# A change to a kernel

A Trainium2 kernel in raw Bass. Each change is traced through the code before it is run; then its result is given, and at the end why.

## The inputs

From the reference program:

~~~python
kernel_name = 'mk_perceiver_d4_seqx_r8_d1c990'
~~~

The reference program's inputs, by name, type and shape:

~~~text
x: float32 [1, 64, 256]
ctx_2048: float32 [1, 6272, 256]
mask_BxS2_ff1: float32 [1, 6272]
mask_BxSx4224_bf0: bool [1, 64, 528]
L0_xattn_Wq: float32 [256, 256]
L0_xattn_bq: float32 [256]
L0_xattn_Wk: float32 [256, 256]
L0_xattn_bk: float32 [256]
L0_xattn_Wv: float32 [256, 256]
L0_xattn_bv: float32 [256]
L0_xattn_Wqf: float32 [64, 16]
L0_xattn_Wkf: float32 [64, 16]
L0_xattn_Wo: float32 [256, 256]
L0_xattn_bo: float32 [256]
L0_attn_Wqkv: float32 [256, 768]
L0_attn_bqkv: float32 [768]
L0_attn_Wo: float32 [256, 256]
L0_attn_bo: float32 [256]
L0_ffn_router_weight: float32 [8, 256]
L0_ffn_sh_gate: float32 [1024, 256]
L0_ffn_sh_up: float32 [1024, 256]
L0_ffn_sh_down: float32 [256, 1024]
L0_ffn_r_gate: float32 [128, 256]
L0_ffn_r_up: float32 [128, 256]
L0_ffn_r_down: float32 [256, 128]
L1_xattn_Wq: float32 [256, 256]
L1_xattn_bq: float32 [256]
L1_xattn_Wkv: float32 [256, 512]
L1_xattn_bkv: float32 [512]
L1_xattn_Wp: float32 [256, 256]
L1_xattn_bp: float32 [256]
L1_attn_w_qkv: float32 [256, 768]
L1_attn_b_qkv: float32 [768]
L1_attn_w_out: float32 [256, 256]
L1_attn_b_out: float32 [256]
L1_ffn_gate_weight: float32 [8, 256]
L1_ffn_gate_lora_A: float32 [16, 256]
L1_ffn_gate_lora_B: float32 [8, 16]
L1_ffn_gate_up_proj: float32 [8, 256, 256]
L1_ffn_down_proj: float32 [8, 128, 256]
L1_ffn_gup_lora_A: float32 [8, 16, 256]
L1_ffn_gup_lora_B: float32 [8, 256, 16]
L1_ffn_down_lora_A: float32 [8, 16, 128]
L1_ffn_down_lora_B: float32 [8, 256, 16]
L2_xattn_ln_w: float32 [256]
L2_xattn_ln_b: float32 [256]
L2_xattn_wq: float32 [2048, 256]
L2_xattn_wq_scale: float32 []
L2_xattn_q_in_scale: float32 [256]
L2_xattn_wqx: float32 [2048, 256]
L2_xattn_wqx_scale: float32 []
L2_xattn_qx_in_scale: float32 [256]
L2_xattn_wk: float32 [1024, 256]
L2_xattn_wk_scale: float32 []
L2_xattn_k_in_scale: float32 [256]
L2_xattn_wv: float32 [1024, 256]
L2_xattn_wv_scale: float32 []
L2_xattn_v_in_scale: float32 [256]
L2_xattn_w_kv_x: float32 [2048, 256]
L2_xattn_qln_w: float32 [128]
L2_xattn_qln_b: float32 [128]
L2_xattn_kln_w: float32 [128]
L2_xattn_kln_b: float32 [128]
L2_xattn_qxln_w: float32 [128]
L2_xattn_qxln_b: float32 [128]
L2_xattn_kxln_w: float32 [128]
L2_xattn_kxln_b: float32 [128]
L2_xattn_wproj: float32 [256, 4096]
L2_xattn_proj_w_scale: float32 []
L2_xattn_proj_in_scale: float32 []
L2_xattn_proj_smooth: float32 [4096]
L2_attn_Wq: float32 [256, 256]
L2_attn_bq: float32 [256]
L2_attn_Wk: float32 [64, 256]
L2_attn_bk: float32 [64]
L2_attn_Wv: float32 [64, 256]
L2_attn_bv: float32 [64]
L2_attn_Wo: float32 [256, 256]
L2_attn_bo: float32 [256]
L2_ffn_ln1_w: float32 [256]
L2_ffn_ln2_w: float32 [256]
L2_ffn_Wq: float32 [256, 256]
L2_ffn_Wk: float32 [256, 256]
L2_ffn_Wv: float32 [256, 256]
L2_ffn_Wo: float32 [256, 256]
L2_ffn_A: float32 [256, 16]
L2_ffn_B: float32 [16, 1024]
L2_ffn_W_in_base: float32 [1024, 256]
L2_ffn_W_up_base: float32 [1024, 256]
L2_ffn_W_down: float32 [256, 1024]
L3_xattn_wq: float32 [256, 256]
L3_xattn_wk: float32 [256, 256]
L3_xattn_wv: float32 [256, 256]
L3_xattn_wo: float32 [256, 256]
L3_attn_Wq: float32 [256, 256]
L3_attn_bq: float32 [256]
L3_attn_Wk: float32 [256, 256]
L3_attn_bk: float32 [256]
L3_attn_Wv: float32 [256, 256]
L3_attn_bv: float32 [256]
L3_attn_convq_w: float32 [256, 1, 3]
L3_attn_convq_b: float32 [256]
L3_attn_convk_w: float32 [256, 1, 3]
L3_attn_convk_b: float32 [256]
L3_attn_ssm_kernel: float32 [256, 256]
L3_attn_D_skip: float32 [256]
L3_attn_Wo: float32 [256, 256]
L3_attn_bo: float32 [256]
L3_ffn_shared_w1: float32 [2, 256, 176]
L3_ffn_shared_b1: float32 [2, 176]
L3_ffn_shared_w2: float32 [2, 176, 256]
L3_ffn_shared_b2: float32 [2, 256]
L3_ffn_routed_w1: float32 [16, 256, 176]
L3_ffn_routed_b1: float32 [16, 176]
L3_ffn_routed_w2: float32 [16, 176, 256]
L3_ffn_routed_b2: float32 [16, 256]
L3_ffn_centroids: float32 [16, 256]
L3_ffn_bias: float32 [16]
~~~

## The kernel

This version passes the check below. Parts that the changes do not touch are left out, as marked.

~~~python
from contextlib import ExitStack
import numpy as np
import concourse.bass as bass
from concourse import mybir
ALU = mybir.AluOpType
ACT = mybir.ActivationFunctionType
AX = mybir.AxisListType.X
F32 = mybir.dt.float32
BF16 = mybir.dt.bfloat16
U32 = mybir.dt.uint32
T = 64
D = 256
# ... lines 13 to 249 left out
def perceiver(nc, io, first=0, last=11):
# ... lines 251 to 261 left out
    with ExitStack() as stack:
# ... lines 263 to 332 left out
        S = sb("S", [128, SK])
# ... lines 334 to 340 left out
        ps = stack.enter_context(nc.psum_tensor("ps", [128, 8, 512], F32))
        psf = ps[:, :, :].rearrange("p b n -> p (b n)")
        def bank(b, n=512, p=128):
# ... lines 344 to 381 left out
        def busy(pe, n, b):
            product = C("ident").bitcast(BF16)
            moving = consts[:, 0:256].bitcast(BF16)
            for _ in range(n):
                pe.matmul(ps[:, b, :], product[:, 0:128], moving, start=True, stop=True)
# ... lines 387 to 415 left out
        def norm_tensor(pe, n, src=xn):
            if transposed_no[n] == 0:
                pe.wait_ge(sem("constants_in"), 16)
            if n in BUSY_NORM:
                busy(pe, *BUSY_NORM[n])
# ... lines 421 to 439 left out
        def out_tensor(pe, s, src, w, piece=None):
            k = outs.index(s)
            if s in BUSY_OUT:
                busy(pe, *BUSY_OUT[s])
# ... lines 444 to 486 left out
        def mha_tensor(pe, s, n, meanwhile=None):
# ... lines 488 to 503 left out
            busy(pe, BUSY_MHA[s][0], 4)
# ... lines 505 to 508 left out
            busy(pe, BUSY_MHA[s][1], 4)
# ... lines 510 to 518 left out
            for c in range(2):
                if not meanwhile:
                    busy(pe, BUSY_MHA[s][2], 4)
# ... lines 522 to 534 left out
            if s in BUSY_OUT:
                busy(pe, *BUSY_OUT[s])
# ... lines 537 to 590 left out
                act.wait_ge(sem("mha_shifted"), 2 * u + c + 1)
                part = scores[:, mha_part(g, c), :]
                act.activation(part, part, ACT.Exp).then_inc(sem("mha_exp_ready"), 1)
            for c in range(2):
                act.wait_ge(sem("mha_probsT_psum"), 2 * u + c + 1)
                act.copy(probsT[:, g // 4 * c:g // 4 * (c + 1), :], cut(bank(m_probsT_bank[c], g // 4 * 128), g // 4, 2 * T))\
                   .then_inc(sem("mha_probsT_ready"), 1)
            out_scalar(act, s)
        def mha_pool(pool, s):
            pool.wait_ge(sem("norm_ready"), norm_no[s if s != 8 else 8.5] + 1)
            pool.memset(m_v, 0.0).then_inc(sem("mha_zeros"), 1)
        def self_attention(s, bias):
            def pe_(pe):
                norm_tensor(pe, s)
                mha_tensor(pe, s, s)
            def dve_(dve):
                norm_vector(dve, s)
                if s == 1:
                    quantise(dve, 3, 4)
                mha_vector(dve, s)
                if s == 1:
                    quantise(dve, 5)
                residual_vector(dve, s, bank(6, D, T), (sem("projected"), outs.index(s) + 1))
            def act_(act):
                norm_scalar(act, s)
                if s == 1:
                    narrow_values(act, 3, 4)
                mha_scalar(act, s)
                if s == 1:
                    narrow_values(act, 5)
            def pool_(pool):
                norm_pool(pool, s)
                mha_pool(pool, s)
                bias_pool(pool, s, bias)
            return pe_, dve_, act_, pool_
        STAGES = {1: self_attention(1, "a0_out"), 4: self_attention(4, "a1_out"), 7: self_attention(7, "a2_out")}
        def rows_of(c):
            return slice(T * c, T * c + T)
        def wide_product(pe, b, src, w, n):
            for k in range(KT):
                for c in range(2):
                    a = 2 * n * k + n * c
                    ins = pe.matmul(ps[rows_of(c), b, 0:n], src(k), w[:, a:a + n], start=k == 0, stop=k == KT - 1, skip_group_check=True)
            return ins
        def split_down(pe, b, src, w):
            for m in range(4):
                for c in range(2):
                    ins = pe.matmul(ps[rows_of(c), b, 0:D], src[:, m, T * c:T * c + T], w[:, (4 * c + m) * D:(4 * c + m + 1) * D],
                                    start=m == 0, stop=m == 3, skip_group_check=True)
            return ins
        def rank_vector(dve, s, n, top, earlier, greater, equal, chosen):
            other, own = spread(s, 1, n), spread(s, 2, n)
            link(dve, "dve", dve.tensor_tensor(greater, other, own, ALU.is_gt))
            link(dve, "dve", dve.tensor_tensor(equal, other, own, ALU.is_equal))
            link(dve, "dve", dve.tensor_tensor(equal, equal, cut(earlier[0:T, :], n, n), ALU.mult))
            link(dve, "dve", dve.tensor_tensor(greater, greater, equal, ALU.add))
            link(dve, "dve", dve.tensor_reduce(chosen, greater, AX, ALU.add))
            link(dve, "dve", dve.tensor_scalar(chosen, chosen, top - 0.5, None, ALU.is_lt))
        f0_act, f0_small = scratch(0, 512), scratch(512, 128, T)
        f0_h, f0_small_h = cut(scratch(1152, 8 * T), 4, 2 * T), scratch(1664, T)
        f0_l = scratch(1728, 8, T)
        f0_max, f0_sum, f0_weight = scratch(1736, 1, T), scratch(1737, 1, T), scratch(1738, 1, T)
        f0_exp, f0_chosen = scratch(1744, 8, T), scratch(1752, 8, T)
        f0_greater, f0_equal = cut(scratch(1760, 64, T), 8, 8), cut(scratch(1824, 64, T), 8, 8)
        f0_parts = ((f0_act, bank(0), bank(1)), (f0_small, ps[0:T, 4, 0:128], ps[0:T, 4, 128:256]))
        def f0_tensor(pe):
            norm_tensor(pe, 2)
            normT_here(pe, 2)
            for b, name in enumerate(("f0_gate", "f0_up")):
                weights_here(pe, name)
                wide_product(pe, b, lambda k: xnT[:, k, 0, :], W(name), 512).then_inc(sem("f0_part_psum"), 1)
            weights_here(pe, "f0_routed")
            w = W("f0_routed")
            for i in range(2):
                for k in range(KT):
                    ins = pe.matmul(ps[0:T, 4, 128 * i:128 * i + 128], xnT[:, k, 0, :], w[:, 256 * i + 128 * k:256 * i + 128 * k + 128],
                                    start=k == 0, stop=k == KT - 1)
            ins.then_inc(sem("f0_hidden_psum"), 1)
            for k in range(KT):
                ins = pe.matmul(ps[0:T, 7, 256:264], xnT[:, k, 0, :], w[:, 768 + 8 * k:776 + 8 * k], start=k == 0, stop=k == KT - 1)
# ... lines 671 to 682 stand in the diff
            pe.wait_ge(sem("f0_small_hT"), 1)
            pe.matmul(bank(5, D, T), f0_small_h, w[:, 512:768], start=True, stop=True).then_inc(sem("f0_out_psum"), 1)
            pe.wait_ge(sem("f0_out_psum"), since("f0_out_psum", 1))
            pe.sem_inc(weights_used, 2)
        def silu_vector(dve, act, g, u, done):
            link(dve, "dve", dve.scalar_tensor_tensor(act, act, 1.0, g, ALU.add, ALU.mult))
# ... lines 689 to 695 stand in the diff
                    dve.wait_ge(sem("f0_part_psum"), 2)
                silu_vector(dve, hidden, g, u, sem("f0_hidden"))
            dve.wait_ge(sem("f0_logits_psum"), since("f0_logits_psum", 1))
            link(dve, "dve", dve.tensor_copy(f0_l, ps[0:T, 7, 256:264]))
            link(dve, "dve", dve.tensor_reduce(f0_max, f0_l, AX, ALU.max))
            dve.tensor_scalar(f0_exp, f0_l, f0_max, None, ALU.subtract).then_inc(sem("f0_shifted"), 1)
            rank_vector(dve, f0_l, 8, 2, C("earlier8"), f0_greater, f0_equal, f0_chosen)
            dve.wait_ge(sem("f0_router_exp"), since("f0_router_exp", 1))
            link(dve, "dve", dve.tensor_tensor(f0_exp, f0_exp, f0_chosen, ALU.mult))
            link(dve, "dve", dve.tensor_reduce(f0_sum, f0_exp, AX, ALU.add))
# ... lines 706 to 711 stand in the diff
            link(dve, "dve", dve.scalar_tensor_tensor(x[:, :], bank(5, D, T), f0_weight, x[:, :], ALU.mult, ALU.add))
        def f0_scalar(act):
# ... lines 714 to 727 stand in the diff
        f1_down_a = x2_keys[:, :, :].rearrange("p a n -> p (a n)")
        f1_low = cut(scratch(1792, 8 * T), 8, T)
        f1_act = [scratch(3500 + 128 * i, 128) for i in range(2)]
        f1_h = cut(scratch(2560, 8 * T), 8, T)
        f1_router = cut(scratch(3072, 16), KT, 8)
        f1_p, f1_chosen = scratch(3088, 8, T), scratch(3096, 8, T)
        f1_max, f1_sum = scratch(3104, 1, T), scratch(3105, 1, T)
        f1_greater, f1_equal = cut(scratch(3112, 64, T), 8, 8), cut(scratch(3176, 64, T), 8, 8)
        f1_down_low = scratch(3240, 128, T)
        f1_down_lowT = scratch(3368, T)
        def f1_tensor(pe):
            weights_here(pe, "f1_gate")
            gate = W("f1_gate")
            for k in range(KT):
                ins = pe.matmul(ps[:, 0, 8 * k:8 * k + 8], gate[0:16, 16 + 128 * k:144 + 128 * k], gate[0:16, 272:280],
                                start=True, stop=True)
            ins.then_inc(sem("f1_delta_psum"), 1)
            norm_tensor(pe, 5)
            normT_here(pe, 5)
            pe.wait_ge(sem("f1_router_ready"), 1)
            pe.sem_inc(weights_used, 1)
            for k in range(KT):
                ins = pe.matmul(ps[0:T, 0, 32:40], xnT[:, k, 0, :], f1_router[:, k, :], start=k == 0, stop=k == KT - 1)
            ins.then_inc(sem("f1_logits_psum"), 1)
            pe.wait_ge(sem("f1_lora_copied"), 2)
            pe.sem_inc(weights_used, 1)
            for k in range(KT):
                ins = pe.matmul(ps[:, 1, 0:T], f1_up_a[:, 128 * k:128 * k + 128], xnT[:, k, 0, :], start=k == 0, stop=k == KT - 1)
            ins.then_inc(sem("f1_low_psum"), 1)
            pe.wait_ge(sem("f1_low_ready"), since("f1_low_ready", 1))
            def up(n):
                weights_here(pe, f"f1_experts{n}")
                if n >= 2:
                    pe.wait_ge(sem("f1_hidden"), since("f1_hidden", n - 1))
                out = [ps[rows_of(i), 2 + n % 2, 0:256] for i in range(2)]
                for k in range(KT):
                    for i in range(2):
                        a = 768 * i + 256 * k
                        pe.matmul(out[i], xnT[:, k, 0, :], W(f"f1_experts{n}")[:, a:a + 256], start=k == 0, stop=False, skip_group_check=True)
                for i in range(2):
                    ins = pe.matmul(out[i], f1_low[:, 2 * n + i, :], f1_up_b, start=False, stop=True, skip_group_check=True)
                ins.then_inc(sem("f1_gates_psum"), 1)
            def turn(n):
                pe.wait_ge(sem("f1_hidden"), since("f1_hidden", n + 1))
                if n >= 2:
                    pe.wait_ge(sem("f1_hT"), since("f1_hT", n - 1))
                pe.transpose(ps[:, 6 + n % 2, 0:2 * T], f1_act[n % 2], C("ident")).then_inc(sem("f1_hT_psum"), 1)
            def down(n):
                pe.wait_ge(sem("f1_hT"), since("f1_hT", n + 1))
                for i in range(2):
                    e = 2 * n + i
                    pe.matmul(ps[rows_of(i), 1, 128:256], f1_h[:, e, :], f1_down_a[:, 128 * e:128 * e + 128], start=n == 0, stop=n == 3,
                              skip_group_check=True)
                if n >= 2:
                    pe.wait_ge(sem("f1_added"), since("f1_added", n - 1))
                for i in range(2):
                    a = 768 * i + 512
                    ins = pe.matmul(ps[rows_of(i), 4 + n % 2, 0:D], f1_h[:, 2 * n + i, :], W(f"f1_experts{n}")[:, a:a + D],
                                    start=True, stop=True, skip_group_check=True)
                ins.then_inc(sem("f1_expert_psum"), 1)
                pe.wait_ge(sem("f1_expert_psum"), since("f1_expert_psum", n + 1))
                pe.sem_inc(weights_used, 1)
            up(0)
            for n in range(1, 4):
                up(n)
                turn(n - 1)
                if n >= 2:
                    down(n - 2)
            turn(3)
            down(2)
            down(3)
            pe.wait_ge(sem("f1_down_low_ready"), 1)
            pe.transpose(ps[:, 0, 64:64 + T], f1_down_low, C("ident")[0:T, 0:T]).then_inc(sem("f1_down_lowT_psum"), 1)
            pe.wait_ge(sem("f1_down_lowT_ready"), since("f1_down_lowT_ready", 1))
            pe.matmul(bank(6, D, T), f1_down_lowT, f1_down_b, start=True, stop=True).then_inc(sem("f1_lora_psum"), 1)
        def f1_vector(dve):
            weights_here(dve, "f1_gate")
            dve.wait_ge(sem("f1_delta_psum"), 1)
            dve.scalar_tensor_tensor(f1_router, cut(ps[:, 0, 0:16], KT, 8), 2.0, cut(W("f1_gate")[:, 0:16], KT, 8),
                                     ALU.mult, ALU.add).then_inc(sem("f1_router_ready"), 1)
# ... lines 808 to 878 left out
        def f2_tensor(pe):
# ... lines 880 to 887 left out
            busy(pe, 2, 3)
# ... lines 889 to 894 left out
            busy(pe, 2, 3)
# ... lines 896 to 900 left out
            busy(pe, 2, 3)
            pe.wait_ge(sem("f2_mod_ready"), since("f2_mod_ready", 1))
            pe.transpose(ps[0:16, 2, 0:T], f2_mod, C("ident")[0:T, 0:T]).then_inc(sem("f2_modT_psum"), 1)
            busy(pe, 2, 3)
# ... lines 905 to 910 left out
            busy(pe, 8, 7)
# ... lines 912 to 968 left out
        def a3_tensor(pe):
# ... lines 970 to 982 left out
            busy(pe, 4, 7)
# ... lines 984 to 991 left out
            busy(pe, 3, 7)
# ... lines 993 to 1001 left out
            busy(pe, 3, 7)
# ... lines 1003 to 1417 left out
        def quantise(dve, *parts):
            for part in parts:
                a, b = 6 * part, min(6 * part + 6, NT)
                if part >= 2:
                    dve.wait_ge(sem("values_narrowed"), part - 1)
                dve.tensor_tensor(cut(value_int16[part % 2][:, 0:(b - a) * D], b - a, D), vals[0:TILE, a:b, :],
                                  spread(value_inv, 1, b - a), ALU.mult).then_inc(sem("values_rounded"), 1)
        def narrow_values(act, *parts):
            for part in parts:
                a, b = 6 * part, min(6 * part + 6, NT)
                act.wait_ge(sem("values_rounded"), part + 1)
                act.copy(vals_int[:, a:b, :].rearrange("p n d -> p (n d)"), value_int16[part % 2][:, 0:(b - a) * D])\
                   .then_inc(sem("values_narrowed"), 1)
# ... lines 1431 to 1441 left out
        def x0_tensor(pe):
            busy(pe, 2, 3)
            norm_tensor(pe, 0)
            busy(pe, 2, 3)
# ... lines 1446 to 1453 left out
            busy(pe, 2, 3)
# ... lines 1455 to 1459 left out
            busy(pe, 2, 3)
# ... lines 1461 to 1466 left out
        def x0_vector(dve):
            value_steps(dve)
            quantise(dve, 0, 1)
# ... lines 1470 to 1478 left out
            quantise(dve, 2)
            residual_vector(dve, 0, bank(6, D, T), (sem("projected"), outs.index(0) + 1))
        def x0_scalar(act):
# ... lines 1482 to 1488 left out
            narrow_values(act, 0, 1)
            out_scalar(act, 0)
            narrow_values(act, 2)
# ... lines 1492 to 1533 left out
        def x1_tensor(pe):
# ... lines 1535 to 1541 left out
            busy(pe, 9, 3)
# ... lines 1543 to 1546 left out
            busy(pe, 6, 3)
# ... lines 1548 to 1580 left out
            for p, b in ((0, 2), (0, 3), (1, 0), (1, 1)):
                busy(pe, 4, 6)
                scores(p, b)
            pe.wait_ge(sem("values_narrowed"), 9)
            for j in range(PAIRS):
                if 0 < j < PAIRS - 1:
                    if j > 1:
                        pe.wait_ge(sem("x1_tile_done"), j - 1)
                    busy(pe, 2, 6 + j % 2)
                if j == PAIRS - 1:
                    pe.wait_ge(sem("x1_scores"), since("x1_scores", PARTS * PAIRS))
                for e in (2, 3):
                    if j + 1 < PAIRS:
                        scores(j + 1, e)
                    else:
                        busy(pe, 4, 0)
                    if j > 0:
                        weigh(j - 1, e)
                    else:
                        busy(pe, 3, 7)
                for e in (0, 1):
                    if j + 2 < PAIRS:
                        scores(j + 2, e)
                    elif j + 1 == PAIRS:
                        busy(pe, 4, 0)
                    weigh(j, e)
            for e in (2, 3):
                busy(pe, 4, 0)
# ... lines 1609 to 1739 left out
        def x2_tensor(pe):
            norm_tensor(pe, 6.5, xr)
            busy(pe, 10, 3)
# ... lines 1743 to 1901 left out
            busy(pe, 9, 7)
# ... lines 1903 to 2557 left out
~~~

## The check

Each version is built for the chip and then run in the instruction-level simulator with its race detector on. The run must end, and the outputs must be finite and agree with the reference within bounds. A version can fail by a data race, a semaphore race, a deadlock, NaN or inf, wrong values, a read of memory that it has not written, or a refusal by the build. The simulator fills memory that was never written with NaN and refuses most reads of bytes that still belong to an earlier tile.

## Change 1, to the kernel above

~~~diff
--- before.py
+++ after.py
@@ -671,12 +671,13 @@
             ins.then_inc(sem("f0_logits_psum"), 1)
             pe.wait_ge(sem("f0_logits_psum"), since("f0_logits_psum", 1))
             pe.sem_inc(weights_used, 2)
-            busy(pe, 6, 6)
+            busy(pe, 2, 6)
             pe.wait_ge(sem("f0_hidden"), since("f0_hidden", 1))
             for m in range(4):
                 pe.transpose(ps[:, 2, 128 * m:128 * m + 128], f0_act[:, 128 * m:128 * m + 128], C("ident"))
             pe.wait_ge(sem("f0_hidden"), since("f0_hidden", 2))
             pe.transpose(ps[:, 3, 0:T], f0_small, C("ident")[0:T, 0:T]).then_inc(sem("f0_hT_psum"), 1)
+            busy(pe, 2, 7)
             pe.wait_ge(sem("f0_hT"), since("f0_hT", 1))
             weights_here(pe, "f0_down")
             split_down(pe, 6, f0_h, W("f0_down"))
@@ -689,7 +690,7 @@
             dve.scalar_tensor_tensor(act, act, 0.5, u, ALU.mult, ALU.mult).then_inc(done, 1)
         def f0_vector(dve):
             norm_vector(dve, 2)
-            quantise(dve, 6, 7, 8)
+            quantise(dve, 6, 7)
             for part, (hidden, g, u) in enumerate(f0_parts):
                 dve.wait_ge(sem("f0_tanh"), since("f0_tanh", part + 1))
                 if part == 0:
@@ -706,6 +707,7 @@
             link(dve, "dve", dve.reciprocal(f0_sum, f0_sum))
             link(dve, "dve", dve.tensor_scalar(f0_exp, f0_exp, f0_sum, None, ALU.mult))
             link(dve, "dve", dve.tensor_reduce(f0_weight, f0_exp, AX, ALU.add))
+            quantise(dve, 8)
             dve.wait_ge(sem("f0_out_psum"), since("f0_out_psum", 1))
             for c in range(2):
                 link(dve, "dve", dve.tensor_tensor(x[:, :], x[:, :], ps[rows_of(c), 6, 0:D], ALU.add))
@@ -714,14 +716,15 @@
             norm_scalar(act, 2)
             act.wait_ge(sem("f0_part_psum"), 1)
             act.activation(f0_act, bank(0), ACT.Tanh, scale=0.5).then_inc(sem("f0_tanh"), 1)
+            narrow_values(act, 6)
             act.wait_ge(sem("f0_hidden_psum"), since("f0_hidden_psum", 1))
             act.activation(f0_small, ps[0:T, 4, 0:128], ACT.Tanh, scale=0.5).then_inc(sem("f0_tanh"), 1)
-            narrow_values(act, 6, 7, 8)
             act.wait_ge(sem("f0_hT_psum"), since("f0_hT_psum", 1))
             act.copy(f0_h, cut(bank(2), 4, 2 * T)).then_inc(sem("f0_hT"), 1)
             act.copy(f0_small_h, ps[:, 3, 0:T]).then_inc(sem("f0_small_hT"), 1)
             act.wait_ge(sem("f0_shifted"), since("f0_shifted", 1))
             act.activation(f0_exp, f0_exp, ACT.Exp).then_inc(sem("f0_router_exp"), 1)
+            narrow_values(act, 7, 8)
         STAGES[2] = (f0_tensor, f0_vector, f0_scalar, lambda pool: norm_pool(pool, 2))
         f1_low_weights = wide[:, :, :].rearrange("p a n -> p (a n)")[:, 0:768]
         f1_up_a, f1_up_b, f1_down_b = f1_low_weights[:, 0:256], f1_low_weights[:, 256:512], f1_low_weights[:, 512:768]
~~~

### Trace

1. The hunks, in order.
 - f0_tensor: `busy(pe, 6, 6)` becomes `busy(pe, 2, 6)`, touching PSUM bank 6. A new `busy(pe, 2, 7)`, touching bank 7, stands after the `f0_small` transpose and before the `f0_hT` wait.
 - f0_vector: `quantise(dve, 6, 7, 8)` becomes `quantise(dve, 6, 7)`.
 - f0_vector, later: `quantise(dve, 8)` follows the `f0_weight` reduce. It touches `value_int16[0]`, `values_narrowed` and `values_rounded`.
 - f0_scalar: `narrow_values(act, 6)` goes between the two Tanh activations, the old three-part call goes, and `narrow_values(act, 7, 8)` goes after the Exp.

2. Shortened call on bank 6: two matmuls instead of six, each `pe.matmul(ps[:, b, :], product[:, 0:128], moving, start=True, stop=True)`. The later use of bank 6 is `split_down(pe, 6, f0_h, ...)`, whose first matmuls carry `start=m == 0`. This is the same engine and the same bank as before, with fewer writes. The call carries no semaphore, so no count moves.

3. Can the quantise/narrow split deadlock?
 - Part p waits `values_narrowed` >= p-1 on the vector side, and `values_rounded` >= p+1 on the scalar side.
 - Part 6 needs narrowed 5 and part 7 needs 6. Stage 1 ends with `narrow_values(act, 5)`, which brings the count to 6.
 - Scalar part 6 needs rounded 7, which part 6 of the vector queue gives before its first `f0_tanh` wait.
 - Vector part 8 needs narrowed 7. That comes from the scalar's part 6, ahead of the second Tanh.
 - Scalar parts 7 and 8 need rounded 8 and 9. Count 9 comes from the moved `quantise(dve, 8)`, which stands after the `f0_router_exp` wait; the scalar's Exp has raised that one already.
 - No cycle appears: `f0_out_psum` needs `f0_hT` and `f0_small_hT`, and both copies precede parts 7 and 8.

4. Are the two halves of `value_int16` safe? Part 8 overwrites half 0 after narrowed 7, hence after part 6 was read. Part 7 fills half 1 after narrowed 6, hence after part 5 was read. The x1 tensor queue waits `values_narrowed` >= 9 before it weighs. Where `value_int16` lies relative to other scratch, and what the next stage's vector and pool queues write, is in lines left out. Nothing is concluded there.

5. The new `busy(pe, 2, 7)`: what does bank 7 hold at that moment? The router logits were put there by `pe.matmul(ps[0:T, 7, 256:264], xnT[:, k, 0, :], w[:, 768 + 8 * k:776 + 8 * k], ...)`, signalled by `f0_logits_psum`. Each busy matmul writes `ps[:, 7, :]`, all 128 partitions and columns 0 to 511, so columns 256 to 263 on partitions 0 to 63 are overwritten with an identity product.

6. Who reads the logits, and when? On the vector queue: `link(dve, "dve", dve.tensor_copy(f0_l, ps[0:T, 7, 256:264]))`. It follows the loop over `f0_parts`, so it comes after both `silu_vector(dve, hidden, g, u, sem("f0_hidden"))` calls.

7. Does any wait on the tensor queue put busy after that copy? Between the logits matmul and the new call the queue's waits are `f0_logits_psum` (its own work), `f0_hidden` for part 1, ahead of four transposes into bank 2, and `f0_hidden` for part 2, ahead of one transpose into bank 3. The strongest vector event among them is the second `f0_hidden` increment, raised by the last instruction of the second silu. The logits copy is issued after that instruction. The next wait, `f0_hT`, stands below the busy call and is met by the scalar engine.

8. Run by hand: `f0_hidden` reaches its second increment. The tensor queue issues one transpose of `f0_small` and then the first busy matmul. Meanwhile the vector queue passes the already met `f0_logits_psum` wait and starts the copy. Both touch bank 7, quadrants 0 and 1, with no semaphore between them. The Trainium skill's PSUM page says a TensorE write and a VectorE read on one bank and quadrant at once are a collision, which hardware does not arbitrate. If the matmul lands first, the routing also uses wrong logits. The pre-change code has no bank 7 write after the logits matmul in this stage's tensor lines, so the hazard is new.

9. Weighing: the unordered write and read of bank 7 is present on every schedule, since no semaphore links them, and the race detector looks for exactly that. Wrong router values would be a consequence seen later. The semaphore counts of the moved parts close. The forecast is a data race on bank 7 between the new busy matmuls and the copy into `f0_l`.

Verdict before the run: it fails with a data race (chance of passing: 3 in 100).

### Result

The version failed with a data race.

~~~text
PsumBankConflict: PSUM bank conflict (core 0): PE WRITE(ps) and the earlier DVE READ(ps) both use PSUM bank 7, partitions 0-31, and nothing orders them: the earlier instruction is DVE instruction #528 and engine PE is only synchronized with DVE instructions through #527.
Prior Instruction I-5199 : DVE TensorCopy wait:S[logits_psum]>=1 out=[dt.float32@S_set+1728:[[6272, 64], [1, 8]]] in=[dt.float32@ps_set+3840:[[4096, 64], [1, 8]]]  update:S[dve_step]++1
Current Instruction I-1130 :  PE Matmult out=[dt.float32@ps_set+3584:[[4096, 128], [1, 512]]] in=[dt.bfloat16@consts_set:[[2154, 128], [1, 512]], dt.bfloat16@consts_set:[[2154, 128], [1, 128]]] start_tensor_calc=True stop_tensor_calc=True tile_size=(128, 128) tile_position=(0, 0) 
~~~

## Trying a fix

Steps 5 to 8 found it: DVE instruction #528, I-5199, is the copy of logits at ps_set+3840 into `f0_l`; I-1130 is a matmul of `busy(pe, 2, 7)`, with PE synchronized only through #527. A repair needs a bank without pending readers; bank 6 already serves this queue.

~~~diff
--- before.py
+++ after.py
@@ -678,5 +678,5 @@
             pe.wait_ge(sem("f0_hidden"), since("f0_hidden", 2))
             pe.transpose(ps[:, 3, 0:T], f0_small, C("ident")[0:T, 0:T]).then_inc(sem("f0_hT_psum"), 1)
-            busy(pe, 2, 7)
+            busy(pe, 2, 6)
             pe.wait_ge(sem("f0_hT"), since("f0_hT", 1))
             weights_here(pe, "f0_down")
~~~

Bank 7 keeps the logits until the copy. Bank 6 was already written by the earlier busy call, and its next writer is `split_down` on the same queue, whose first matmuls start both row halves afresh. No count changes. The remaining risk is the later `quantise(dve, 8)` and `narrow_values(act, 7, 8)`: the next stage may reuse `value_int16` memory in lines left out. That could show as a second race, but passing is more likely. Chance of passing: 85 in 100.

The patched version passed the check.

The run confirms that two filler matmuls on bank 6 pass at the same place in the queue; the patched version was not run on a chip. It cures the fault without an added wait and gives up no part of the change. "A repair needs a bank without pending readers" is too narrow: a wait for the copy before the busy call would also do. The printed lines show no second place to mend.

## Why change 1 failed

The deciding rule is the Trainium skill's, on its PSUM page: a TensorE write and a VectorE read at once on one bank and quadrant raise `PSUM_COLLISION` and spoil the read. The check enforces order between the two. On a chip, a matmul that lands before the copy would also replace the logits. Before the change, no printed tensor line of this stage wrote bank 7 after the logits matmul, so the copy needed no further guard.

The trace in hindsight. Steps 5 to 8 hold and decided it. The result bears out step 9's forecast: the check stops at the conflict, before any output is compared. Step 4 left the placement of `value_int16` open, because those lines are left out; the patched version keeps the same split of quantise and narrow and passes, which settles steps 3 and 4 for the check. No second fault was named.

To carry over. When a matmul is added or moved, list every access by other engines to the PSUM bank and quadrants it writes that may still be pending. Check that a wait ahead of the matmul, directly or through a third engine, covers each such access itself and not only the instruction just before it.
